# A change to a kernel

A Trainium2 kernel in Tile for eight cores. Each change is traced through the code before it is run; then its result is given, and at the end why.

## The reference

~~~python
import numpy as np
import jax
import jax.numpy as jnp
def _softmax(x, axis=-1):
    return jax.nn.softmax(x, axis=axis)
def _gelu(x):
    return jax.nn.gelu(x, approximate=True)
def _silu(x):
    return jax.nn.silu(x)
def _sigmoid(x):
    return jax.nn.sigmoid(x)
def _layernorm(x, axis=-1, eps=1e-05):
    m = jnp.mean(x, axis=axis, keepdims=True)
    v = jnp.var(x, axis=axis, keepdims=True)
    return (x - m) / jnp.sqrt(v + eps)
def _scatter_add(tgt, idx, src, axis=0):
    return tgt.at[idx].add(src)
def _segment_sum(src, seg, n):
    return jax.ops.segment_sum(src, seg, n)
kernel_name = 'mk_xattn_ffn_d1_seqx_r4_8bca31'
def setup_float32(seed: int=0):
    np.random.seed(seed)
    _w = jnp.asarray
    def _rec_inputs():
        import jax
        import jax.numpy as jnp
        _rk = jax.random.key(0)
        x = 7.22e-05 + 1 * jax.random.normal(jax.random.fold_in(_rk, 1), (8, 512, 256), jnp.float32)
        _lenS = 512 - jax.random.randint(jax.random.fold_in(_rk, 7), (8,), 0, max(1, 512 // 4) + 1, jnp.int32)
        _lenS2 = 1024 - jax.random.randint(jax.random.fold_in(_rk, 8), (8,), 0, max(1, 1024 // 4) + 1, jnp.int32)
        _ctx_1024P = jax.random.normal(jax.random.fold_in(_rk, 11), (8, 16, 256), jnp.float32)
        _ctx_1024c = jax.random.dirichlet(jax.random.fold_in(_rk, 511), 0.3 * jnp.ones((16,), jnp.float32), (8, 1024))
        _ctx_1024t = jnp.einsum('bsk,bkd->bsd', _ctx_1024c, _ctx_1024P)
        _ctx_1024t = _ctx_1024t * jax.lax.rsqrt(jnp.mean(jnp.square(_ctx_1024t)) + 1e-12) * 0.953939
        ctx_1024 = -5.15168e-05 + 0.999825 * (_ctx_1024t + 0.3 * jax.random.normal(jax.random.fold_in(_rk, 611), (8, 1024, 256), jnp.float32))
        return (x, ctx_1024)
    x, ctx_1024 = _rec_inputs()
    def _L0_xattn_setup():
        import jax, jax.numpy as jnp
        import numpy as np
        HEAD_DIM = 64
        D_MODEL = 256
        key = jax.random.key(0)
        ks = jax.random.split(key, 6)
        B, S_NEW, S_CACHE, D = (4, 512, 1536, D_MODEL)
        w_scale = 1.0 / np.sqrt(D)
        return {'hidden_states': jax.random.normal(ks[0], (B, S_NEW, D), dtype=jnp.float32), 'cached_key': jax.random.normal(ks[1], (B, S_CACHE, D), dtype=jnp.float32), 'cached_value': jax.random.normal(ks[2], (B, S_CACHE, D), dtype=jnp.float32), 'Wq': jax.random.normal(ks[3], (D, D), dtype=jnp.float32) * w_scale, 'bq': jnp.zeros((D,), dtype=jnp.float32), 'Wk': jax.random.normal(ks[4], (D, D), dtype=jnp.float32) * w_scale, 'bk': jnp.zeros((D,), dtype=jnp.float32), 'Wv': jax.random.normal(ks[5], (D, D), dtype=jnp.float32) * w_scale, 'bv': jnp.zeros((D,), dtype=jnp.float32)}
    _L0_xattn_all = _L0_xattn_setup()
    _L0_xattn_in = {k: v for k, v in _L0_xattn_all.items() if k in ('Wq', 'bq', 'Wk', 'bk', 'Wv', 'bv')}
    del _L0_xattn_all
    def _L0_ffn_setup():
        import jax, jax.numpy as jnp
        import numpy as np
        E, D, F = (8, 256, 1024)
        LN_EPS = 1e-05
        key = jax.random.key(0)
        k = jax.random.split(key, 8)
        x = jax.random.normal(k[0], (4, 512, D), jnp.float32)
        centroids = jax.random.normal(k[1], (E, D), jnp.float32) * 0.1
        ln_g = jnp.ones((E, D), jnp.float32)
        ln_b = jnp.zeros((E, D), jnp.float32)
        w1 = jax.random.normal(k[2], (E, F, D), jnp.float32) * (1.0 / np.sqrt(D))
        b1 = jnp.zeros((E, F), jnp.float32)
        w2 = jax.random.normal(k[3], (E, D, F), jnp.float32) * (1.0 / np.sqrt(F))
        b2 = jnp.zeros((E, D), jnp.float32)
        return {'input_features': x, 'centroids': centroids, 'ln_g': ln_g, 'ln_b': ln_b, 'w1': w1, 'b1': b1, 'w2': w2, 'b2': b2}
    _L0_ffn_all = _L0_ffn_setup()
    _L0_ffn_in = {k: v for k, v in _L0_ffn_all.items() if k in ('centroids', 'ln_g', 'ln_b', 'w1', 'b1', 'w2', 'b2')}
    del _L0_ffn_all
    return {'x': x, 'ctx_1024': ctx_1024, 'L0_xattn_Wq': _L0_xattn_in['Wq'], 'L0_xattn_bq': _L0_xattn_in['bq'], 'L0_xattn_Wk': _L0_xattn_in['Wk'], 'L0_xattn_bk': _L0_xattn_in['bk'], 'L0_xattn_Wv': _L0_xattn_in['Wv'], 'L0_xattn_bv': _L0_xattn_in['bv'], 'L0_ffn_centroids': _L0_ffn_in['centroids'], 'L0_ffn_ln_g': _L0_ffn_in['ln_g'], 'L0_ffn_ln_b': _L0_ffn_in['ln_b'], 'L0_ffn_w1': _L0_ffn_in['w1'], 'L0_ffn_b1': _L0_ffn_in['b1'], 'L0_ffn_w2': _L0_ffn_in['w2'], 'L0_ffn_b2': _L0_ffn_in['b2']}
def reference_float32(x, ctx_1024, L0_xattn_Wq, L0_xattn_bq, L0_xattn_Wk, L0_xattn_bk, L0_xattn_Wv, L0_xattn_bv, L0_ffn_centroids, L0_ffn_ln_g, L0_ffn_ln_b, L0_ffn_w1, L0_ffn_b1, L0_ffn_w2, L0_ffn_b2):
    import jax
    import jax.numpy as jnp
    def _L0_xattn_ref(hidden_states, cached_key, cached_value, Wq, bq, Wk, bk, Wv, bv):
        import jax, jax.numpy as jnp
        import numpy as np
        HEAD_DIM = 64
        D_MODEL = 256
        q = jnp.einsum('bsd,ed->bse', hidden_states, Wq) + bq
        new_k = jnp.einsum('bsd,ed->bse', hidden_states, Wk) + bk
        new_v = jnp.einsum('bsd,ed->bse', hidden_states, Wv) + bv
        k = jnp.concatenate([cached_key, new_k], axis=1)
        v = jnp.concatenate([cached_value, new_v], axis=1)
        scale = 1.0 / jnp.sqrt(jnp.asarray(HEAD_DIM, dtype=q.dtype))
        scores = jnp.einsum('bqd,bkd->bqk', q, k) * scale
        probs = jax.nn.softmax(scores, axis=-1)
        out = jnp.einsum('bqk,bkd->bqd', probs, v)
        return out
    def _L0_ffn_ref(input_features, centroids, ln_g, ln_b, w1, b1, w2, b2):
        import jax, jax.numpy as jnp
        import numpy as np
        E, D, F = (8, 256, 1024)
        LN_EPS = 1e-05
        x = input_features.reshape(-1, D)
        aff = jax.lax.stop_gradient(x) @ centroids.T
        assign = jnp.argmax(aff, axis=1)
        onehot = jax.nn.one_hot(assign, E, dtype=x.dtype)
        mu = jnp.mean(x, axis=-1, keepdims=True)
        var = jnp.mean((x - mu) ** 2, axis=-1, keepdims=True)
        xhat = (x - mu) * jax.lax.rsqrt(var + LN_EPS)
        xn = xhat[None, :, :] * ln_g[:, None, :] + ln_b[:, None, :]
        h = jax.nn.relu(jnp.einsum('etd,efd->etf', xn, w1) + b1[:, None, :])
        y = x[None, :, :] + jnp.einsum('etf,edf->etd', h, w2) + b2[:, None, :]
        alpha = jax.nn.sigmoid(x @ centroids.T)
        a = alpha.T[:, :, None]
        gated = a * y + (1.0 - a) * x[None, :, :]
        out = jnp.einsum('te,etd->td', onehot, gated)
        return out.reshape(input_features.shape)
    x = x + _L0_xattn_ref(_layernorm(x, axis=-1), ctx_1024, ctx_1024, L0_xattn_Wq, L0_xattn_bq, L0_xattn_Wk, L0_xattn_bk, L0_xattn_Wv, L0_xattn_bv)
    x = x + _L0_ffn_ref(_layernorm(x, axis=-1), L0_ffn_centroids, L0_ffn_ln_g, L0_ffn_ln_b, L0_ffn_w1, L0_ffn_b1, L0_ffn_w2, L0_ffn_b2)
    return x
_drawn_inputs = setup_float32
def setup_float32(seed=0):
    import zlib
    import numpy as np
    out = dict(_drawn_inputs(seed))
    spreads = {'L0_xattn_bq': (0.0, 0.1),
     'L0_xattn_bk': (0.0, 0.1),
     'L0_xattn_bv': (0.0, 0.1),
     'L0_ffn_ln_g': (1.0, 0.2),
     'L0_ffn_ln_b': (0.0, 0.285),
     'L0_ffn_b1': (0.0, 0.281),
     'L0_ffn_b2': (0.0, 0.1)}
    factors = {}
    for name, (base, spread) in spreads.items():
        noise = np.random.default_rng([zlib.crc32(name.encode()), seed]).standard_normal(out[name].shape)
        drawn = base * np.exp(spread * noise) if base else spread * noise
        out[name] = jnp.asarray(drawn.astype(out[name].dtype))
    for name, factor in factors.items():
        out[name] = (out[name] * factor).astype(out[name].dtype)
    return out
def setup_inputs():
    return {k: jnp.asarray(v).astype(jnp.bfloat16) for k, v in setup_float32(0).items()}
def reference(**inputs):
    out = reference_float32(**{k: v.astype(jnp.float32) for k, v in inputs.items()})
    return jax.tree.map(lambda v: v.astype(jnp.bfloat16), out)
~~~

## The kernel

This version passes the check below.

~~~python
from contextlib import ExitStack
from concourse import bass, dve_ops, mybir
from concourse.libnrt import PhysicalAddress, get_dma_mask_from_physical, logical_to_physical_core_id
F32 = mybir.dt.float32
F16 = mybir.dt.float16
BF16 = mybir.dt.bfloat16
I32 = mybir.dt.int32
ALU = mybir.AluOpType
ACT = mybir.ActivationFunctionType
AX = mybir.AxisListType
ET = mybir.EngineType
EPS = 1e-5
FMAX = 3.4028234e38
NT = 4
NS = NT * 128
WARM = 10
def input_shard_spec():
    return {
        "x": (("core_a", "core_b", "hbm"), None, None),
        "ctx_1024": (("core_a", "core_b", "hbm"), None, None),
    }
def kernel(tc, ins, outs):
    nc = tc.nc
    out = outs[0]
    x_d = ins["x"]
    ctx_d = ins["ctx_1024"]
    stack = ExitStack()
    with (
        tc.sbuf_pool(name="consts", bufs=1) as cp,
        tc.sbuf_pool(name="weights", bufs=1) as wp,
        tc.sbuf_pool(name="acts", bufs=1) as ap_,
        tc.sbuf_pool(name="work", bufs=2) as kp,
        tc.manual_schedule(engines={ET.PE, ET.Activation, ET.DVE, ET.Pool}),
    ):
        pp = stack.enter_context(tc.psum_pool(name="psum", bufs=1))
        psum = pp.tile([128, 8, 512], F32, name="psum")
        turn = {"swap": 0, "up": 0, "down": 0}
        def view(ap, shape, dtype):
            n = 1
            for d in shape:
                n *= d
            if dtype is not F32:
                ap = ap.bitcast(dtype)
            ap = ap[:, 0:n]
            return ap.rearrange("p (a b) -> p a b", b=shape[1]) if len(shape) == 2 else ap
        def bank(b, shape=(512,), dtype=F32):
            return view(psum[:, b, :], shape, dtype)
        def swap(shape=(512,), dtype=F32):
            t = turn["swap"] % 2
            turn["swap"] += 1
            return view(psum[:, 6 + t, :], shape, dtype)
        def up_banks():
            t = turn["up"] % 3
            turn["up"] += 1
            return psum[:, 2 * t:2 * t + 2, :]
        def down_bank(shape=(512,), dtype=F32):
            t = turn["down"] % 2
            turn["down"] += 1
            return view(psum[:, 6 + t, :], shape, dtype)
        x_sb = ap_.tile([128, 4, 256], BF16, name="x_sb")
        xv = x_d.rearrange("b (p i) d -> p (b i) d", i=4)
        for h in range(2):
            nc.sync.dma_start(out=x_sb[:, 2 * h:2 * h + 2, :], in_=xv[:, 2 * h:2 * h + 2, :])
        wT = {n: wp.tile([128, 2, 256], BF16, name=f"w{n}T") for n in ("q", "k", "v")}
        ctxT = ap_.tile([128, 2, 1024], BF16, name="ctxT")
        v_ctx = ap_.tile([128, 8, 260], BF16, name="v_ctx")
        for n in ("q", "k"):
            nc.sync.dma_start_transpose(out=wT[n][:], in_=ins[f"L0_xattn_W{n}"][:, :])
        nc.sync.dma_start_transpose(out=ctxT[:], in_=ctx_d.rearrange("b t d -> (b t) d"))
        nc.sync.dma_start_transpose(out=wT["v"][:], in_=ins["L0_xattn_Wv"][:, :])
        nc.sync.dma_start(
            out=v_ctx[:, :, 0:256], in_=ctx_d.rearrange("b (c p) d -> p (b c) d", p=128)
        )
        bqk = cp.tile([4, 128], BF16, name="bqk")
        bv = cp.tile([1, 256], BF16, name="bv")
        w1T, w2T = [], []
        for e in range(0, 8, 2):
            a = wp.tile([128, 2, 2048], BF16, name=f"w1T{e}")
            nc.sync.dma_start_transpose(out=a[:], in_=ins["L0_ffn_w1"][e:e + 2].rearrange("e f d -> (e f) d"))
            b = wp.tile([128, 8, 512], BF16, name=f"w2T{e}")
            nc.sync.dma_start_transpose(out=b[:], in_=ins["L0_ffn_w2"][e:e + 2].rearrange("e d f -> (e d) f"))
            for j in range(2):
                w1T.append(a[:, :, j * 1024:(j + 1) * 1024])
                w2T.append(b[:, :, j * 256:(j + 1) * 256])
        stage = cp.tile([128, 128], BF16, name="stage")
        ones = cp.tile([128, 128], F16, name="ones")
        nc.vector.memset(ones[:], 1.0)
        warm = cp.tile([128, 512], F16, name="warm")
        nc.vector.memset(warm[:], 0.0)
        ident = cp.tile([128, 128], F16, name="ident")
        nc.gpsimd.affine_select(out=ident[:], in_=ones[:], compare_op=ALU.is_equal, fill=0.0,
                                base=0, pattern=[[-1, 128]], channel_multiplier=1)
        nc.gpsimd.dma_start(out=bqk[0:2, :], in_=ins["L0_xattn_bq"].rearrange("(t p) -> t p", p=128))
        nc.gpsimd.dma_start(out=bqk[2:4, :], in_=ins["L0_xattn_bk"].rearrange("(t p) -> t p", p=128))
        nc.gpsimd.dma_start(out=bv[:], in_=ins["L0_xattn_bv"].rearrange("(o d) -> o d", o=1))
        cA = cp.tile([128, 2], F32, name="cA")
        nc.vector.memset(cA[:, 0:1], 1.0)
        nc.vector.memset(cA[:, 1:2], 1.0 + EPS)
        cB = cp.tile([128, 2], F32, name="cB")
        nc.vector.memset(cB[:, 0:1], EPS)
        nc.vector.memset(cB[:, 1:2], EPS * EPS)
        junk = cp.tile([128, 2], F32, name="junk")
        nc.scalar.activation(out=junk[:], in_=cA[:], func=ACT.Sqrt)
        one8 = cp.tile([128, 1], F32, name="one8")
        nc.vector.memset(one8[:], 1.0)
        mhalf = cp.tile([128, 4], F32, name="mhalf")
        nc.vector.memset(mhalf[:], -0.5)
        v_new = ap_.tile([128, 4, 260], F16, name="v_new")
        nc.vector.memset(v_ctx[:, :, 256:257], 1.0)
        nc.vector.memset(v_new[:, :, 256:257], 1.0)
        identb = cp.tile([128, 128], BF16, name="identb")
        nc.vector.tensor_copy(out=identb[:], in_=ident[:])
        def dummy(n, w=512):
            for _ in range(n):
                nc.tensor.matmul(psum[:, 1, 0:w], ones[:], warm[:, 0:w], start=True, stop=True)
        dummy(WARM)
        st = kp.tile([128, 4, 6], F32, name="st1")
        mv = cp.tile([128, 4, 2], F32, name="mv1")
        rstd = cp.tile([128, 4], F32, name="rstd1")
        xn = ap_.tile([128, 4, 256], F16, name="xn")
        xnT = ap_.tile([128, 2, 512], F16, name="xnT")
        def xn_stats(i):
            nc.vector.bn_stats(out=st[:, i, :], in_=x_sb[:, i, :])
        def xn_aggr(i):
            nc.vector.bn_aggr(out=mv[:, i, :], in_=st[:, i, :])
        def xn_rstd(g):
            nc.scalar.activation(out=rstd[:, 2 * g:2 * g + 2], in_=mv[:, 2 * g:2 * g + 2, 1], func=ACT.Sqrt,
                                 bias=cB[:, 0:1])
        def xn_rec(g):
            nc.vector.reciprocal(out=rstd[:, 2 * g:2 * g + 2], in_=rstd[:, 2 * g:2 * g + 2])
        def xn_norm(i):
            nc.vector.tensor_scalar(out=xn[:, i, :], in0=x_sb[:, i, :], scalar1=mv[:, i, 0:1],
                                    scalar2=rstd[:, i:i + 1], op0=ALU.subtract, op1=ALU.mult)
        def xn_tr(g):
            pt = swap((2, 256), F16)
            for j in range(2):
                for k in range(2):
                    nc.tensor.transpose(pt[:, k, j * 128:(j + 1) * 128], xn[:, 2 * g + j, k * 128:(k + 1) * 128],
                                        ident[:])
            if g == 0:
                nc.scalar.copy(out=xnT[:, :, 0:256], in_=pt)
            else:
                nc.vector.tensor_copy(out=xnT[:, :, 256:512], in_=pt)
        xn_stats(0)
        xn_stats(1)
        xn_aggr(0)
        xn_aggr(1)
        xn_rstd(0)
        xn_stats(2)
        xn_rec(0)
        xn_stats(3)
        xn_aggr(2)
        xn_aggr(3)
        xn_rstd(1)
        xn_norm(0)
        xn_norm(1)
        xn_rec(1)
        xn_norm(2)
        xn_norm(3)
        xn_tr(0)
        pbq = bank(5, (4,), BF16)
        nc.tensor.transpose(pbq, bqk[:], identb[0:4, 0:4])
        bqkT = cp.tile([128, 6], F32, name="bqkT")
        nc.vector.tensor_copy(out=bqkT[:, 0:4], in_=pbq)
        nc.vector.tensor_scalar(out=bqkT[:, 4:6], in0=bqkT[:, 0:2], scalar1=0.125, scalar2=None, op0=ALU.mult)
        dummy(2)
        xn_tr(1)
        qT = ap_.tile([128, 2, 512], F16, name="qT")
        kT = ap_.tile([128, 2, 512], F16, name="kT")
        def proj(nm, dst, bo, c0, n, banks, engs):
            for ke in range(2):
                ps = banks[ke]
                for kd in range(2):
                    nc.tensor.matmul(ps[:, 0:n], wT[nm][:, kd, ke * 128:(ke + 1) * 128], xnT[:, kd, c0:c0 + n],
                                     start=kd == 0, stop=kd == 1)
                if engs[ke] is nc.vector:
                    nc.vector.tensor_scalar(out=dst[:, ke, c0:c0 + n], in0=ps[:, 0:n],
                                            scalar1=bqkT[:, bo + ke:bo + ke + 1],
                                            scalar2=0.125 if nm == "q" else 1.0, op0=ALU.add, op1=ALU.mult)
                else:
                    sb = 4 if nm == "q" else 2
                    nc.scalar.activation(out=dst[:, ke, c0:c0 + n], in_=ps[:, 0:n], func=ACT.Identity,
                                         bias=bqkT[:, sb + ke:sb + ke + 1], scale=0.125 if nm == "q" else 1.0)
        proj("q", qT, 0, 0, 256, (bank(0), bank(1)), (nc.vector, nc.scalar))
        proj("k", kT, 2, 0, 512, (bank(5), bank(3)), (nc.vector, nc.scalar))
        nc.scalar.activation(out=junk[:], in_=cA[:], func=ACT.Exp)
        def v_proj(g):
            ps = swap((2, 256))
            for j in range(2):
                i = 2 * g + j
                nc.tensor.matmul(ps[:, j, :], ones[0:1, :], bv[:], start=True, stop=False)
                for kd in range(2):
                    nc.tensor.matmul(ps[:, j, :], xnT[:, kd, i * 128:(i + 1) * 128], wT["v"][:, kd, :],
                                     start=False, stop=kd == 1)
            nc.vector.tensor_copy(out=v_new[:, 2 * g:2 * g + 2, 0:256], in_=ps)
        for nm, r0, r1 in (("centroids", 112, 128), ("b1", 0, 64), ("b2", 64, 80), ("ln_g", 80, 96), ("ln_b", 96, 112)):
            nc.gpsimd.dma_start(out=stage[r0:r1, :], in_=ins[f"L0_ffn_{nm}"].rearrange("e (t p) -> (e t) p", p=128))
        par = cp.tile([128, 128], F32, name="par")
        cT = cp.tile([128, 2, 2, 8], F16, name="cT")
        b1T = lambda e, t: par[:, e * 8 + t:e * 8 + t + 1]
        b2T = lambda e, t: par[:, 64 + e * 2 + t:65 + e * 2 + t]
        gT = lambda e, t: par[:, 80 + e * 2 + t:81 + e * 2 + t]
        bT = lambda e, t: par[:, 96 + e * 2 + t:97 + e * 2 + t]
        upper = cp.tile([128, 128], F16, name="upper")
        io = cp.tile([128, 512], I32, name="io")
        iof = cp.tile([128, 512], F16, name="iof")
        io8 = cp.tile([128, 8], mybir.dt.uint32, name="io8")
        xs = ap_.tile([128, 2, 2 * NS], F16, name="xs")
        yes = [ap_.tile([128, 2, NS], F16, name=f"ye{j}") for j in range(2)]
        def late_consts():
            nc.gpsimd.affine_select(out=upper[:], in_=ones[:], compare_op=ALU.is_gt, fill=0.0,
                                    base=0, pattern=[[1, 128]], channel_multiplier=-1)
            nc.gpsimd.iota(io[:], pattern=[[1, 512]], base=0, channel_multiplier=0)
            nc.gpsimd.tensor_copy(out=iof[:], in_=io[:])
            nc.gpsimd.iota(io8[:], pattern=[[1, 8]], base=0, channel_multiplier=0)
            nc.gpsimd.memset(xs[:, :, NS:2 * NS], 0.0)
            for j in range(2):
                nc.gpsimd.memset(yes[j][:], 0.0)
        c16 = cp.tile([128, 2, 8], F16, name="c16")
        def late_params_a():
            pst = swap((128,), BF16)
            nc.tensor.transpose(pst, stage[:], identb[:])
            nc.vector.tensor_copy(out=par[:], in_=pst)
            nc.vector.tensor_copy(out=c16[:], in_=par[:, 112:128].rearrange("p (e t) -> p t e", t=2))
        def late_params_b():
            cen = par[:, 112:128].rearrange("p (e t) -> p t e", t=2)
            cc_ = cp.tile([128, 2, 8], F32, name="cc_")
            pc = swap((8,))
            for k in range(2):
                nc.tensor.matmul(pc, ones[:], c16[:, k, :], start=k == 0, stop=k == 1)
            for k in range(2):
                nc.vector.scalar_tensor_tensor(out=cc_[:, k, :], in0=pc, scalar=-1.0 / 256, in1=cen[:, k, :],
                                               op0=ALU.mult, op1=ALU.add)
            nc.vector.tensor_copy(out=cT[:, 0, :, :], in_=cc_[:])
            nc.vector.tensor_tensor(out=cT[:, 1, :, :], in0=cc_[:], in1=cT[:, 0, :, :], op=ALU.subtract)
        S, P, NM, M3, PT, X1, H_, HT, XH, C, PA, MI = ({} for _ in range(12))
        M2 = ap_.tile([128, NT, 2], F32, name="M2")
        R2 = ap_.tile([128, NT, 2], F32, name="R2")
        oh = ap_.tile([128, NT, 8], F16, name="oh")
        ohc = ap_.tile([128, NT, 8], F16, name="ohc")
        mxs = ap_.tile([128, NT, 8], F32, name="mxs")
        def Smm(i, j):
            if i >= NT:
                return
            ps = bank((4, 5, 2, 3, 0, 1, 4, 5, 3, 0, 1, 4)[3 * i + j])
            for k in range(2):
                rhs = ctxT[:, k, j * 512:(j + 1) * 512] if j < 2 else kT[:, k, :]
                nc.tensor.matmul(ps, qT[:, k, i * 128:(i + 1) * 128], rhs, start=k == 0, stop=k == 1)
            S[i, j] = ps
        def Smax(i, j):
            if i >= NT:
                return
            if j == 0:
                M3[i] = kp.tile([128, 3], F32, name="m3", bufs=3)
            nc.vector.tensor_reduce(out=M3[i][:, j:j + 1], in_=S[i, j], axis=AX.X, op=ALU.max)
            if j == 2:
                NM[i] = kp.tile([128, 1], F32, name="nmax", bufs=3)
                nc.vector.tensor_reduce(out=NM[i][:], in_=M3[i][:], axis=AX.X, op=ALU.max, negate=True)
        def Pexp(i):
            if i >= NT:
                return
            for j in range(3):
                P[i, j] = kp.tile([128, 512], F16, name=f"P{j}")
                nc.scalar.activation(out=P[i, j][:], in_=S[i, j], func=ACT.Exp, bias=NM[i][:])
        def PTr(i, j):
            pt = swap((4, 128), F16)
            for c in range(4):
                nc.tensor.transpose(pt[:, c, :], P[i, j][:, c * 128:(c + 1) * 128], ident[:])
            PT[i, j] = kp.tile([128, 4, 128], F16, name=f"PT{j}")
            if (i, j) in ((2, 1), (3, 1), (3, 2)):
                nc.vector.tensor_copy(out=PT[i, j][:], in_=pt)
            else:
                nc.scalar.copy(out=PT[i, j][:], in_=pt)
        PO = {}
        def PV(i):
            po = bank(2)
            for c in range(12):
                rhs = v_ctx[:, c, 0:257] if c < 8 else v_new[:, c - 8, 0:257]
                nc.tensor.matmul(po[:, 0:257], PT[i, c // 4][:, c % 4, :], rhs, start=c == 0, stop=c == 11)
            PO[i] = po
        def ln_a(i):
            po = PO[i]
            rec = kp.tile([128, 1], F32, name="rec")
            nc.vector.reciprocal(out=rec[:], in_=po[:, 256:257])
            X1[i] = ap_.tile([128, 256], F16, name=f"x1_{i}")
            nc.vector.scalar_tensor_tensor(out=X1[i][:], in0=po[:, 0:256], scalar=rec[:], in1=x_sb[:, i, :],
                                           op0=ALU.mult, op1=ALU.add)
        def ln_b(i):
            s6 = kp.tile([128, 6], F32, name="s6")
            nc.vector.bn_stats(out=s6[:], in_=X1[i][:])
            nc.vector.bn_aggr(out=M2[:, i, :], in_=s6[:])
        def ln_c(i):
            nc.vector.scalar_tensor_tensor(out=R2[:, i, :], in0=cA[:], scalar=M2[:, i, 1:2], in1=cB[:],
                                           op0=ALU.mult, op1=ALU.add)
            nc.gpsimd.tensor_tensor(out=R2[:, i, :], in0=R2[:, i, :], in1=mhalf[:, 0:2], op=ALU.pow)
        def ln_d(i):
            XH[i] = ap_.tile([128, 256], F16, name=f"xh{i}")
            nc.vector.tensor_scalar(out=XH[i][:], in0=X1[i][:], scalar1=M2[:, i, 0:1], scalar2=R2[:, i, 1:2],
                                    op0=ALU.subtract, op1=ALU.mult)
        def ln_e(i):
            cs = kp.tile([128, 2], F32, name="cs")
            nc.gpsimd.tensor_tensor(out=cs[:, 0:1], in0=R2[:, i, 0:1], in1=one8[:], op=ALU.add)
            nc.gpsimd.tensor_tensor(out=cs[:, 1:2], in0=R2[:, i, 0:1], in1=M2[:, i, 0:1], op=ALU.mult)
            C[i] = ap_.tile([128, 256], F32, name=f"C{i}")
            nc.gpsimd.tensor_scalar(out=C[i][:], in0=X1[i][:], scalar1=cs[:, 0:1], scalar2=cs[:, 1:2],
                                    op0=ALU.mult, op1=ALU.subtract)
        def xTr(i):
            pt = swap((2, 128), F16)
            for k in range(2):
                nc.tensor.transpose(pt[:, k, :], X1[i][:, k * 128:(k + 1) * 128], ident[:])
            HT[i] = kp.tile([128, 2, 128], F16, name="hT")
            if i < NT - 1:
                nc.scalar.copy(out=HT[i][:], in_=pt)
            else:
                nc.vector.tensor_copy(out=HT[i][:], in_=pt)
        def aff(i):
            pa = swap((8,))
            for n in range(4):
                nc.tensor.matmul(pa, HT[i][:, n % 2, :], cT[:, n // 2, n % 2, :], start=n == 0, stop=n == 3)
            PA[i] = pa
        def route(i, step):
            if i < 0:
                return
            if step == 0:
                nc.vector.max(out=mxs[:, i, :], in_=PA[i])
            elif step == 1:
                MI[i] = kp.tile([128, 8], mybir.dt.uint32, name="mi")
                nc.vector.max_index(out=MI[i][:], in_max=mxs[:, i, :], in_values=PA[i])
            else:
                m = MI[i][:, 0:1].to_broadcast([128, 8])
                nc.vector.tensor_tensor(out=ohc[:, i, :], in0=io8[:], in1=m, op=ALU.is_gt)
                nc.vector.tensor_tensor(out=oh[:, i, :], in0=io8[:], in1=m, op=ALU.is_equal)
        def ranks(a):
            def bc(t, n):
                return t[:, a:a + 1, :].to_broadcast([128, n, 8])
            if a == 0:
                nc.tensor.matmul(pr[:].rearrange("p a e -> p (a e)"), ones[:], warm[:, 0:(NT + 2) * 8],
                                 start=True, stop=False)
            nc.tensor.matmul(pr[:, 0:NT + 1, :], ones[:], bc(ohc, NT + 1), start=False, stop=False)
            nc.tensor.matmul(pr[:, a + 2:NT + 2, :], ones[:], bc(oh, NT - a), start=False, stop=False)
            nc.tensor.matmul(pr[:, a + 1, :], upper[:], oh[:, a, :], start=False, stop=a == NT - 1)
        late_consts()
        for j in range(3):
            Smm(0, j)
            Smax(0, j)
        proj("q", qT, 0, 256, 256, (swap(), swap()), (nc.scalar, nc.scalar))
        Pexp(0)
        Smm(1, 0)
        Smax(1, 0)
        v_proj(0)
        Smm(1, 1)
        Smax(1, 1)
        v_proj(1)
        Smm(1, 2)
        Smax(1, 2)
        for i in range(NT):
            p = i - 1
            PTr(i, 0)
            Smm(i + 2, 0)
            Smax(i + 2, 0)
            if i == 0:
                late_params_a()
            PTr(i, 1)
            if p >= 0:
                xTr(p)
                ln_b(p)
            Smm(i + 2, 1)
            Smax(i + 2, 1)
            if p >= 0:
                ln_c(p)
            PTr(i, 2)
            if i == 0:
                late_params_b()
            if i == 1:
                aff(p)
            Pexp(i + 1)
            PV(i)
            if i > 1:
                aff(p)
            if p >= 0:
                route(p, 0)
                ln_d(p)
                ln_e(p)
                route(p, 1)
                route(p, 2)
            Smm(i + 2, 2)
            ln_a(i)
            Smax(i + 2, 2)
        pr = bank(0, (NT + 2, 8))
        ranks(0)
        ranks(1)
        ranks(2)
        dummy(1)
        xTr(3)
        dummy(1)
        aff(3)
        route(3, 0)
        route(3, 1)
        route(3, 2)
        ln_b(3)
        dummy(3)
        ranks(3)
        dummy(3)
        T = range(NT)
        sl = kp.tile([128, NT, 8], F32, name="sl")
        nc.vector.tensor_tensor(out=sl[:], in0=pr[:, 1:NT + 1, :], in1=oh[:], op=ALU.mult)
        ri = kp.tile([1, 16], I32, name="ri")
        nc.vector.tensor_scalar(out=ri[:, 0:8], in0=pr[0:1, NT + 1, :], scalar1=1.0, scalar2=None, op0=ALU.max)
        slot = kp.tile([128, NT], F32, name="slot")
        nc.vector.tensor_reduce(out=slot[:], in_=sl[:], axis=AX.X, op=ALU.add)
        nc.vector.tensor_copy(out=ri[:, 8:16], in_=pr[0:1, 0, :])
        Pm = kp.tile([128, NT, NS], F16, name="Pm")
        for a in T:
            nc.vector.tensor_scalar(out=Pm[:, a, :], in0=iof[:], scalar1=slot[:, a:a + 1],
                                    scalar2=None, op0=ALU.is_equal)
            if a == 0:
                ln_c(3)
            if a == 2:
                ln_d(3)
                ln_e(3)
        PTm = kp.tile([128, NT, NT, 128], F16, name="PTm")
        nc.sync.dma_start_transpose(out=PTm[:].rearrange("p a b t -> p (a b) t"), in_=Pm[:].rearrange("p a s -> p (a s)"))
        pss = [psum[:, 4 + k, :] for k in range(2)]
        for a in T:
            for k in range(2):
                nc.tensor.matmul(pss[k][:], XH[a][:, k * 128:(k + 1) * 128], Pm[:, a, :],
                                 start=a == 0, stop=a == NT - 1)
        why = "counts and offsets of a 512-slot sort are in range by construction"
        cnt, offs = [], []
        for q in range(2):
            _, v = nc.values_load_multi_w_load_instructions(
                ri[0:1, 4 * q:4 * q + 4], engines=[ET.PE, ET.Activation, ET.DVE],
                min_val=1, max_val=NS, skip_runtime_bounds_check_because=why)
            cnt += list(v)
            _, v = nc.values_load_multi_w_load_instructions(
                ri[0:1, 8 + 4 * q:12 + 4 * q], engines=[ET.DVE, ET.Pool],
                min_val=0, max_val=NS, skip_runtime_bounds_check_because=why)
            offs += list(v)
        engs = {ET.PE: nc.tensor, ET.Activation: nc.scalar, ET.DVE: nc.vector}
        shapes = {}
        def shp(et, e, kind=0):
            if (et, e, kind) not in shapes:
                sr = engs[et].shape_register(e + 8 * kind)
                dims = ([(1, cnt[e])], [(1, cnt[e]), (512, 2)], [(0, cnt[e]), (1, 2)])[kind]
                engs[et].move_shape([sr], [dims])
                shapes[(et, e, kind)] = sr
            return shapes[(et, e, kind)]
        X = {0: kp.tile([128, 2, NS], BF16, name="xe", bufs=3)}
        sr = shp(ET.Activation, 0)
        nc.scalar.activation(out=X[0][:, 0, :].shape_from_register(sr), in_=pss[0].shape_from_register(sr),
                             func=ACT.Identity, bias=bT(0, 0), scale=gT(0, 0))
        sr = shp(ET.DVE, 0)
        nc.vector.tensor_scalar(out=X[0][:, 1, :].shape_from_register(sr), in0=pss[1].shape_from_register(sr),
                                scalar1=gT(0, 1), scalar2=bT(0, 1), op0=ALU.mult, op1=ALU.add)
        nc.scalar.copy(out=xs[:, 0, 0:NS], in_=pss[0][:])
        nc.vector.tensor_copy(out=xs[:, 1, 0:NS], in_=pss[1][:])
        al = cp.tile([128, NT], F32, name="al")
        def gates():
            nc.vector.tensor_tensor(out=al[:], in0=mxs[:, :, 0], in1=R2[:, :, 0], op=ALU.mult)
            nc.scalar.activation(out=al[:], in_=al[:], func=ACT.Exp, scale=-1.0)
            nc.vector.tensor_scalar(out=al[:], in0=al[:], scalar1=1.0, scalar2=None, op0=ALU.add)
            nc.vector.reciprocal(out=al[:], in_=al[:])
        ys = kp.tile([128, 2, 2 * NS], F16, name="ysT")
        H, PS = {}, {}
        def xsel(e, k):
            if e > 7:
                return
            if k == 0:
                X[e] = kp.tile([128, 2, NS], BF16, name="xe", bufs=3)
            nc.vector.tensor_scalar(out=X[e][:, k, :], in0=xs[:, k, bass.ds(offs[e], NS)],
                                    scalar1=gT(e, k), scalar2=bT(e, k), op0=ALU.mult, op1=ALU.add)
        def up(e, q):
            if e > 7:
                return
            if q == 0:
                H[e] = kp.tile([128, 8, NS], BF16, name="He")
            srp = shp(ET.PE, e)
            f0 = (0, 4, 2, 6)[q]
            ps = up_banks()
            for j in range(2):
                for k in range(2):
                    nc.tensor.matmul(ps[:, j, :].shape_from_register(srp), w1T[e][:, k, (f0 + j) * 128:(f0 + j + 1) * 128],
                                     X[e][:, k, :].shape_from_register(srp), start=k == 0, stop=k == 1)
            if f0 < 4:
                sr = shp(ET.Activation, e)
                for j in range(2):
                    nc.scalar.activation(out=H[e][:, f0 + j, :].shape_from_register(sr),
                                         in_=ps[:, j, :].shape_from_register(sr), func=ACT.Relu, bias=b1T(e, f0 + j))
            else:
                b1 = par[:, e * 8 + f0:e * 8 + f0 + 2].rearrange("p (j o) -> p j o", o=1).to_broadcast([128, 2, NS])
                nc.vector.custom_op(
                    dve_ops.TENSOR_ADD_SAT, out=H[e][:, f0:f0 + 2, :].shape_from_register(shp(ET.DVE, e, 1)),
                    in0=ps[:].shape_from_register(shp(ET.DVE, e, 1)),
                    in1=b1.shape_from_register(shp(ET.DVE, e, 2)), s0=FMAX, s1=0.0)
        def down(e, n):
            if e < 0:
                return
            ye = yes[e % 2]
            srp, sr = shp(ET.PE, e), shp(ET.Activation, e)
            k = n // 2
            if n % 2 == 0:
                PS[e, k] = down_bank()
            ps = PS[e, k]
            for f in range(4 * (n % 2), 4 * (n % 2) + 4):
                nc.tensor.matmul(ps[:].shape_from_register(srp), w2T[e][:, f, k * 128:(k + 1) * 128],
                                 H[e][:, f, :].shape_from_register(srp), start=f == 0, stop=f == 7)
            if n % 2 == 1:
                nc.scalar.activation(out=ye[:, k, :].shape_from_register(sr),
                                     in_=ps[:].shape_from_register(sr), func=ACT.Identity,
                                     bias=b2T(e, k))
                if e >= 5:
                    nc.vector.tensor_copy(out=ys[:, k, bass.ds(offs[e], NS)], in_=ye[:, k, :])
                elif k == 1:
                    nc.gpsimd.tensor_copy(out=ys[:, :, bass.ds(offs[e], NS)], in_=ye[:])
        xsel(1, 0)
        xsel(1, 1)
        for e in range(9):
            for q in range(4):
                up(e, q)
                down(e - 1, q)
                if q == 1:
                    xsel(e + 2, 0)
                if q == 3:
                    xsel(e + 2, 1)
            if e == 6:
                gates()
                ev = ap_.tile([128, 8, NT, 256], BF16, name="every")
                cc = stack.enter_context(tc.collective(replica_groups=[list(range(8))], shared_outs=[ev[:]], sems=2 * NT))
        warmup = down_bank()
        for _ in range(2):
            nc.tensor.matmul(warmup[:], ones[:], warm[:], start=True, stop=True)
        yn = kp.tile([128, NT, 256], F16, name="yn")
        for g in range(2):
            pt = down_bank((2, 256), F16)
            for j in range(2):
                for k in range(2):
                    nc.tensor.transpose(pt[:, j, k * 128:(k + 1) * 128],
                                        ys[:, k, (2 * g + j) * 128:(2 * g + j + 1) * 128], ident[:])
            if g == 0:
                nc.vector.tensor_copy(out=yn[:, 0:2, :], in_=pt[:])
            else:
                nc.scalar.copy(out=yn[:, 2, :], in_=pt[:, 0, :])
                nc.vector.tensor_copy(out=yn[:, 3, :], in_=pt[:, 1, :])
        z = [ap_.tile([128, 256], BF16, name=f"z{a}") for a in T]
        for a in T:
            ps = psum[:, a, :]
            for b in T:
                nc.tensor.matmul(ps[:, 0:256], PTm[:, a, b, :], yn[:, b, :],
                                 start=b == 0, stop=b == NT - 1)
            nc.vector.scalar_tensor_tensor(out=z[a][:], in0=ps[:, 0:256], scalar=al[:, a:a + 1], in1=C[a][:],
                                           op0=ALU.mult, op1=ALU.add)
        ov = out.rearrange("b (p i) d -> p b i d", i=4)
        for arm in tc.SwitchCoreId([ET.Pool, ET.SP], n=256):
            rank = arm.logical % 8
            mask_of = {}
            dst = logical_to_physical_core_id(arm.logical - rank, arm.node_id_4, trn_type="TRN2")
            if rank:
                pa = PhysicalAddress.from_phys(dst)
                for a in T:
                    cc.remote_dma(ev[:, rank, a, :], z[a][:], remote_sem=cc.sems[2 * a + rank // 4], pid=pa.pnc,
                                  routing_id=arm.pa.rid, dma_engine_mask=get_dma_mask_from_physical(arm.pa.phys, dst))
            else:
                for a in T:
                    nc.sync.dma_start(out=ov[:, 0, a, :], in_=z[a][:])
                cc.wait_entry_barrier(synchronizes=[ev[:]])
                for a in T:
                    for r0, r1 in ((1, 4), (4, 8)):
                        total = sum(
                            get_dma_mask_from_physical(
                                logical_to_physical_core_id(arm.logical + r, arm.node_id_4, trn_type="TRN2"), dst
                            ).bit_count()
                            for r in range(r0, r1)
                        )
                        cc.wait_inc(cc.sems[2 * a + r0 // 4], total, acquire=[ev[:, r0:r1, a, :]])
                        nc.sync.dma_start(out=ov[:, r0:r1, a, :], in_=ev[:, r0:r1, a, :])
        stack.close()
~~~

## The check

Each version is built for the chip and then run in the instruction-level simulator with its race detector on. The run must end, and the outputs must be finite and agree with the reference within bounds. A version can fail by a data race, a semaphore race, a deadlock, NaN or inf, wrong values, a read of memory that it has not written, or a refusal by the build. The simulator fills memory that was never written with NaN and refuses most reads of bytes that still belong to an earlier tile. Tile gives a tile its slot at its first write; tiles of one tag take their slots in the order in which the code first writes them, while other ready work may be reordered; a deadlock over slots is found when the kernel is built.

## Change 1, to the kernel above

~~~diff
--- before.py
+++ after.py
@@ -72,7 +72,7 @@
             out=v_ctx[:, :, 0:256], in_=ctx_d.rearrange("b (c p) d -> p (b c) d", p=128)
         )
         bqk = cp.tile([4, 128], BF16, name="bqk")
-        bv = cp.tile([1, 256], BF16, name="bv")
+        bv = cp.tile([128, 256], BF16, name="bv")
         w1T, w2T = [], []
         for e in range(0, 8, 2):
             a = wp.tile([128, 2, 2048], BF16, name=f"w1T{e}")
@@ -92,7 +92,7 @@
                                 base=0, pattern=[[-1, 128]], channel_multiplier=1)
         nc.gpsimd.dma_start(out=bqk[0:2, :], in_=ins["L0_xattn_bq"].rearrange("(t p) -> t p", p=128))
         nc.gpsimd.dma_start(out=bqk[2:4, :], in_=ins["L0_xattn_bk"].rearrange("(t p) -> t p", p=128))
-        nc.gpsimd.dma_start(out=bv[:], in_=ins["L0_xattn_bv"].rearrange("(o d) -> o d", o=1))
+        nc.gpsimd.dma_start(out=bv[:], in_=ins["L0_xattn_bv"].rearrange("(o d) -> o d", o=1).to_broadcast([128, 256]))
         cA = cp.tile([128, 2], F32, name="cA")
         nc.vector.memset(cA[:, 0:1], 1.0)
         nc.vector.memset(cA[:, 1:2], 1.0 + EPS)
@@ -188,11 +188,12 @@
             ps = swap((2, 256))
             for j in range(2):
                 i = 2 * g + j
-                nc.tensor.matmul(ps[:, j, :], ones[0:1, :], bv[:], start=True, stop=False)
                 for kd in range(2):
                     nc.tensor.matmul(ps[:, j, :], xnT[:, kd, i * 128:(i + 1) * 128], wT["v"][:, kd, :],
-                                     start=False, stop=kd == 1)
-            nc.vector.tensor_copy(out=v_new[:, 2 * g:2 * g + 2, 0:256], in_=ps)
+                                     start=kd == 0, stop=kd == 1)
+            nc.vector.tensor_tensor(out=v_new[:, 2 * g:2 * g + 2, 0:256], in0=ps,
+                                    in1=bv[:].rearrange("p (o d) -> p o d", o=1).to_broadcast([128, 2, 256]),
+                                    op=ALU.add)
         for nm, r0, r1 in (("centroids", 112, 128), ("b1", 0, 64), ("b2", 64, 80), ("ln_g", 80, 96), ("ln_b", 96, 112)):
             nc.gpsimd.dma_start(out=stage[r0:r1, :], in_=ins[f"L0_ffn_{nm}"].rearrange("e (t p) -> (e t) p", p=128))
         par = cp.tile([128, 128], F32, name="par")
@@ -267,15 +268,18 @@
             for c in range(4):
                 nc.tensor.transpose(pt[:, c, :], P[i, j][:, c * 128:(c + 1) * 128], ident[:])
             PT[i, j] = kp.tile([128, 4, 128], F16, name=f"PT{j}")
-            if (i, j) in ((2, 1), (3, 1), (3, 2)):
+            if i == 2 or (i, j) == (3, 1):
                 nc.vector.tensor_copy(out=PT[i, j][:], in_=pt)
             else:
                 nc.scalar.copy(out=PT[i, j][:], in_=pt)
         PO = {}
-        def PV(i):
+        def PV(i, between=()):
             po = bank(2)
             for c in range(12):
                 rhs = v_ctx[:, c, 0:257] if c < 8 else v_new[:, c - 8, 0:257]
+                if c == 8:
+                    for f in between:
+                        f()
                 nc.tensor.matmul(po[:, 0:257], PT[i, c // 4][:, c % 4, :], rhs, start=c == 0, stop=c == 11)
             PO[i] = po
         def ln_a(i):
@@ -309,7 +313,7 @@
             for k in range(2):
                 nc.tensor.transpose(pt[:, k, :], X1[i][:, k * 128:(k + 1) * 128], ident[:])
             HT[i] = kp.tile([128, 2, 128], F16, name="hT")
-            if i < NT - 1:
+            if i < 1:
                 nc.scalar.copy(out=HT[i][:], in_=pt)
             else:
                 nc.vector.tensor_copy(out=HT[i][:], in_=pt)
@@ -353,7 +357,7 @@
         v_proj(1)
         Smm(1, 2)
         Smax(1, 2)
-        for i in range(NT):
+        for i in range(2):
             p = i - 1
             PTr(i, 0)
             Smm(i + 2, 0)
@@ -371,21 +375,45 @@
             PTr(i, 2)
             if i == 0:
                 late_params_b()
-            if i == 1:
+            if p >= 0:
                 aff(p)
             Pexp(i + 1)
-            PV(i)
-            if i > 1:
-                aff(p)
+            PV(i, (lambda: Smm(i + 2, 2),))
             if p >= 0:
-                route(p, 0)
+                for s in range(3):
+                    route(p, s)
+            Smax(i + 2, 2)
+            if p >= 0:
                 ln_d(p)
                 ln_e(p)
-                route(p, 1)
-                route(p, 2)
-            Smm(i + 2, 2)
-            ln_a(i)
-            Smax(i + 2, 2)
+            else:
+                ln_a(i)
+        Pexp(3)
+        for j in range(3):
+            PTr(2, j)
+        PV(2)
+        ln_a(1)
+        ln_b(1)
+        xTr(1)
+        ln_c(1)
+        ln_d(1)
+        ln_e(1)
+        ln_a(2)
+        PTr(3, 0)
+        PTr(3, 1)
+        aff(1)
+        PTr(3, 2)
+        for s in range(3):
+            route(1, s)
+        xTr(2)
+        ln_b(2)
+        PV(3, (lambda: aff(2),))
+        ln_c(2)
+        for s in range(3):
+            route(2, s)
+        ln_a(3)
+        ln_d(2)
+        ln_e(2)
         pr = bank(0, (NT + 2, 8))
         ranks(0)
         ranks(1)
@@ -447,13 +475,11 @@
             return shapes[(et, e, kind)]
         X = {0: kp.tile([128, 2, NS], BF16, name="xe", bufs=3)}
         sr = shp(ET.Activation, 0)
-        nc.scalar.activation(out=X[0][:, 0, :].shape_from_register(sr), in_=pss[0].shape_from_register(sr),
-                             func=ACT.Identity, bias=bT(0, 0), scale=gT(0, 0))
-        sr = shp(ET.DVE, 0)
-        nc.vector.tensor_scalar(out=X[0][:, 1, :].shape_from_register(sr), in0=pss[1].shape_from_register(sr),
-                                scalar1=gT(0, 1), scalar2=bT(0, 1), op0=ALU.mult, op1=ALU.add)
+        for j in range(2):
+            nc.scalar.activation(out=X[0][:, j, :].shape_from_register(sr), in_=pss[j].shape_from_register(sr),
+                                 func=ACT.Identity, bias=bT(0, j), scale=gT(0, j))
+        nc.vector.tensor_copy(out=xs[:, 1, 0:NS], in_=pss[1][:])
         nc.scalar.copy(out=xs[:, 0, 0:NS], in_=pss[0][:])
-        nc.vector.tensor_copy(out=xs[:, 1, 0:NS], in_=pss[1][:])
         al = cp.tile([128, NT], F32, name="al")
         def gates():
             nc.vector.tensor_tensor(out=al[:], in0=mxs[:, :, 0], in1=R2[:, :, 0], op=ALU.mult)
@@ -465,7 +491,7 @@
         def xsel(e, k):
             if e > 7:
                 return
-            if k == 0:
+            if e not in X:
                 X[e] = kp.tile([128, 2, NS], BF16, name="xe", bufs=3)
             nc.vector.tensor_scalar(out=X[e][:, k, :], in0=xs[:, k, bass.ds(offs[e], NS)],
                                     scalar1=gT(e, k), scalar2=bT(e, k), op0=ALU.mult, op1=ALU.add)
@@ -512,8 +538,8 @@
                     nc.vector.tensor_copy(out=ys[:, k, bass.ds(offs[e], NS)], in_=ye[:, k, :])
                 elif k == 1:
                     nc.gpsimd.tensor_copy(out=ys[:, :, bass.ds(offs[e], NS)], in_=ye[:])
+        xsel(1, 1)
         xsel(1, 0)
-        xsel(1, 1)
         for e in range(9):
             for q in range(4):
                 up(e, q)
~~~

### Trace

**Step 1. The hunks in order.**
- `bv` grows from `[1, 256]` to `[128, 256]` and is loaded by a DMA with a broadcast source.
- `v_proj` drops the ones-by-`bv` matmul. `start` moves to `kd == 0`, and a VectorE add from swap banks 6/7 into `v_new` brings in the bias.
- `PTr` moves the copies of (2,0) and (2,2) to VectorE, and (3,2) to ScalarE.
- `PV` takes `between` callables, run at `c == 8`. Its bank stays `bank(2)`.
- `xTr` copies on VectorE from i = 1.
- The main loop shrinks to `range(2)`, with a hand-written tail for blocks 1 to 3: tags `P*`, `PT*`, `hT`, `mi`, `m3`, `nmax`, `s6`, `cs`, `rec`, and banks 0 to 7.
- Both halves of `X[0]` are now made on ScalarE from banks 4 and 5, and the `xs` copies are reordered.
- `xsel` allocates on `e not in X`, and the first two calls are swapped.

**Step 2. `bv`.** The old tile already reserved 512 bytes on every partition, so space does not grow. The DMA source repeats one row 128 times. The Trainium skill's DMA page lets a source repeat; only a destination may not. The bytes are written before `v_proj` reads them.

**Step 3. `v_proj`.** For each j, `kd=0` starts and `kd=1` accumulates, then j = 1 starts in the other half of the same bank. Does the second start harm the first group? It clears bits over the bank, but group j = 0 is finished and its data stays. The add has one PSUM input and one SBUF input, so the limit of one PSUM tensor input is kept, and its output is SBUF. Shapes are `[128,2,256]` on all three operands. Column 256 of `v_new` is still set by the memset.

**Step 4. Score banks, loop trip i = 0.** The list gives S[0] banks 4,5,2; S[1] banks 3,0,1; S[2] banks 4,5,3; S[3] banks 0,1,4. Trip 0 writes S[2,0] into 4 and S[2,1] into 5, after `Pexp(0)` read both. `Pexp(1)` then reads 3,0,1. `PV(0)` writes bank 2, whose S[0,2] was read by `Pexp(0)`. At c = 8 the callable writes S[2,2] into bank 3, already read by `Pexp(1)`. The open group sits in bank 2, so a start in bank 3 clears none of its bits. The lambda is called inside the same trip, so `i` is 0. `Smax(2,2)` then makes `NM[2]`. As p = -1, the `else` runs `ln_a(0)`, which reads bank 2 holding PV(0). Correct.

**Step 5. Trip i = 1.** `Smm(3,0)` writes bank 0 and `Smm(3,1)` bank 1, both read by `Pexp(1)`. `xTr(0)`, `ln_b(0)`, `ln_c(0)` and `aff(0)` have X1[0]. `Pexp(2)` reads 4,5,3. `PV(1)` writes bank 2 and, midway, `Smm(3,2)` writes bank 4 after `Pexp(2)`. `route(0, 0..2)`, `Smax(3,2)`, `ln_d(0)` and `ln_e(0)` follow. As p = 0, the branch taken is `if p >= 0`, so the `else` with `ln_a(i)` does not run. At the end of the loop bank 2 holds PV(1), unread.

**Step 6. Who reads PV(1)?** The tail runs `Pexp(3)`, three `PTr(2, j)`, then `PV(2)`, and only then `ln_a(1)`. Does `PV(2)` use another bank? `po = bank(2)` takes no argument from i, and `bank` returns `psum[:, b, :]` without rotation. So `PO[1]` and `PO[2]` are the same bytes, columns 0 to 256 of bank 2. `PV(2)` begins with `start=c == 0`, which overwrites PV(1). Dependencies follow traced order, so `ln_a(1)` waits for the last matmul of `PV(2)` and reads block 2's sums.

`ln_a(1)` thus computes `po[:, 0:256] * rec + x_sb[:, 1, :]` with block 2's attention, and `ln_a(2)` reads the same bank again for block 2. No line saves PV(1) in SBUF beforehand: the only reader of `PO[1]` is `ln_a(1)`.

**Step 7. Does something flag this first?** The two `PV` writes are both on TensorE, in order, in one bank. The read is traced after the second write and ordered by it, so no race is present. The bytes are written, in the same `psum` tile, so no unwritten or stale-tile read arises. Column 256 is a positive sum of exponentials, so `rec` is finite.

**Step 8. Size of the error.** X1[1] holds x plus the attention result of another 128 tokens. Scores are scaled by 0.125 over 256 dimensions, so rows attend differently, and context values are of order one. The wrong term enters x directly, then the layernorm, the routing and the gated output of a quarter of the rows. That is far above rounding.

**Step 9. Tail slots.** `P*` has two slots: P[3] reuses P[1], transposed in trip 1. `PT*`: PT[2] follows PV(0), and PT[3] follows PV(1) and is written after PV(2). `hT`: HT[2] takes the slot of HT[0], read by `aff(0)`; HT[3] that of HT[1], read by `aff(1)`. `mi` likewise: `route(2)` comes after `route(0)`. `m3` and `nmax` have three. No cycle appears.

**Step 10. Swap banks in the tail.** `aff(1)` takes one bank, `PTr(3,2)` the other, `route(1)` reads PA[1], and only then does `xTr(2)` take the first again. `aff(2)` inside `PV(3)` is read by `route(2)` before the next swap. `ln_a(2)` precedes `PV(3)`, so block 2 itself is right. `ln_a(3)` follows `PV(3)`.

**Step 11. The X hunks.** `X[0]` and the `xs` copies read banks 4 and 5 from ScalarE and VectorE; Tile's bank tracking serializes same-bank pairs. Scale and bias are `[128,1]` operands, legal for an ACTIVATE. `X[1]` is created by `xsel(1, 1)`, and `X[2]` onward by k = 0. `shp(ET.DVE, 0)` is not needed elsewhere; kinds 1 and 2 are made on their own.

**Step 12. Weighing.** One certain fault stands: `PV(2)` overwrites bank 2 before `ln_a(1)` reads PV(1), on every schedule. It is ordered and finite, and nothing earlier stops the build or the run. The forecast is a finished run whose output differs in the second token of each group of four and in what routing makes of it.

Verdict before the run: it gives wrong values (chance of passing: 3 in 100).

### Result

The version gave wrong values.

~~~text
AssertionError: relative error 2.532656e-01 > 2e-2
assert 0.2532655538307581 < 0.02
~~~

## Trying a fix

Steps 5 and 6 found this: `PV(2)` overwrites `PO[1]` before `ln_a(1)` reads it. The relative error 2.532656e-01 against 2e-2 fits block 1 built from block 2's attention. The repair can put the read first; moving `ln_a(1)` suffices and needs no extra bank.

~~~diff
--- before.py
+++ after.py
@@ -392,6 +392,6 @@
         for j in range(3):
             PTr(2, j)
+        ln_a(1)
         PV(2)
-        ln_a(1)
         ln_b(1)
         xTr(1)
~~~

With the swap, every `PV(i)` result in bank 2 is read by `ln_a(i)` before the next `PV`, for all four blocks. `PV(2)` gains a wait on `ln_a(1)`, which needs only the finished `PV(1)`, so no cycle arises. No tile, bank or slot is added. The hand-written tail keeps swap readers ahead of rewrites. The remaining risk is a second value fault hidden by the large first error. Chance of passing: 93 in 100.

The patched version passed the check.

The run confirms that reading PV(1) before `PV(2)` cures the fault; the patched version was not run on a chip. Putting PV(2) in bank 5, free once `Pexp(2)` has read S[2,1], would be another place to mend. "needs only the finished `PV(1)`" is false: `ln_a(1)` also stands behind the `PTr(2, j)` copies in VectorE's order, which `PV(2)` awaits anyway.

## Why change 1 failed

The rule: a matmul with `start=True` overwrites what its output covers, so a finished sum must be read before the next group starts on the same bytes. It rests on the Trainium skill's page on PSUM and on `bank`, which does not rotate. Tile keeps the traced order of conflicting accesses to one tile and cannot restore the intended one. Before the change, `ln_a(i)` stood in the same trip as `PV(i)`. A chip would be harmed too: matmuls complete in program order (not run).

The trace in hindsight. The forecast was right. Step 6 decided it: "`bank` returns `psum[:, b, :]` without rotation", with `PV(2)` printed before `ln_a(1)`. Step 5 supplied the other half: the `else` with `ln_a(i)` is skipped at p = 0. Both hold, and the patched version, which differs only in the order of those two calls, passed. The failing run bears out step 7, since it ended with finite values and no race, and step 8 in that the error is above the bound; the size there was an estimate, not a count. No step rested on left-out lines.

To carry over. When a software pipeline is reordered so that a consumer moves behind the next iteration's producer, list for each fixed PSUM bank every writer and reader in the new order, and check that each finished result is read before the next write that covers its bytes. A start elsewhere in the bank leaves finished data alone, as in `v_proj`.
